# A change to a kernel

A Trainium2 kernel in raw Bass. Each change is traced through the code before it is run; then its result is given, and at the end why.

## The inputs

From the reference program:

~~~python
kernel_name = 'mk_prb_d2_jaxref_r8_0c3c84'
~~~

The reference program's inputs, by name, type and shape:

~~~text
L0_attn_x: float32 [8, 512, 128]
L0_attn_Q: float32 [64, 128, 16]
L0_attn_K: float32 [64, 128, 16]
L0_attn_V: float32 [64, 128, 16]
L0_attn_W: float32 [128, 64, 16]
L0_ffn_router_weight: float32 [32, 128]
L0_ffn_e_score_bias: float32 [32]
L0_ffn_gate_up_proj: float32 [32, 128, 128]
L0_ffn_down_proj: float32 [32, 128, 64]
L0_ffn_shared_gate_w: float32 [128, 128]
L0_ffn_shared_up_w: float32 [128, 128]
L0_ffn_shared_down_w: float32 [128, 128]
L1_attn_norm_w: float32 [128]
L1_attn_Wq: float32 [128, 128]
L1_attn_Wk: float32 [128, 64]
L1_attn_Wv: float32 [128, 64]
L1_attn_Wo: float32 [128, 128]
L1_attn_gate: float32 []
L1_attn_log_temperature: float32 []
L1_ffn_qweights: int32 [6, 128, 128]
L1_ffn_scales: float32 [6, 128, 8]
L1_ffn_biases: float32 [6, 128]
L1_ffn_lora_a: float32 [6, 32, 128]
L1_ffn_lora_b: float32 [6, 128, 32]
L1_ffn_ln_gamma: float32 [3, 128]
L1_ffn_ln_beta: float32 [3, 128]
~~~

## The kernel

This version passes the check below. Parts that the changes do not touch are left out, as marked.

~~~python
from contextlib import ExitStack
import concourse.bass as bass
from concourse import mybir
F32 = mybir.dt.float32
F32R = mybir.dt.float32r
BF16 = mybir.dt.bfloat16
I32 = mybir.dt.int32
U32 = mybir.dt.uint32
ACT = mybir.ActivationFunctionType
ALU = mybir.AluOpType
AX = mybir.AxisListType.X
P = 128
B, T, D = 8, 512, 128
TILES = T // P
H0, DQ = 16, 64
PAIRS = H0 // 2
E, I, TOPK = 32, 64, 6
UNITS = 1 + E // 2
H1, KV1, HD1 = 4, 2, 32
QKV1 = (H1 + 2 * KV1) * HD1
R, GROUP, NLIN = 32, 16, 6
BLOCKS = NLIN // 2
# ... lines 23 to 25 left out
NORM_MIN = 1e-12
NEG = -1e30
GONE = -3e38
TAKEN = 3e38
SCALE0 = (DQ / D) / DQ
OUT0 = 1.0 / H0
G = 4
ROUNDS0 = B * PAIRS
TT = B * TILES
LNS = 1 + BLOCKS
# ... lines 36 to 41 stand in the diff
def split_matmul(nc, out, lhs, rhs, start, stop, **kw):
    (lh, ll), (rh, rl) = lhs, rhs
    nc.tensor.matmul(out, lh, rh, start=start, stop=False, **kw)
    nc.tensor.matmul(out, lh, rl, start=False, stop=False, **kw)
    return nc.tensor.matmul(out, ll, rh, start=False, stop=stop, **kw)
class Chain:
    def __init__(self, eng, sem, base):
        self.eng, self.sem, self.base, self.n = eng, sem, base, 0
    def step(self, ins):
        ins.then_inc(self.sem, 1)
        self.n += 1
        self.eng.wait_ge(self.sem, self.base + self.n)
        return self
def build(nc, a, out_dram):
    with ExitStack() as ctx:
        def sb(name, shape, dt=F32):
            return ctx.enter_context(nc.sbuf_tensor(name, shape, dt))
        def sem(name):
            return ctx.enter_context(nc.semaphore(name))
        x_all = sb("x_all", [P, B, TILES, D])
        wraw = sb("wraw", [P, UNITS, 2 * P])
        wqkv_raw = wraw[:, 0:12, :].rearrange("p u n -> p (u n)")
        wqkv_hi = sb("wqkv_hi", [P, 3, PAIRS, P], F32R)
        wqkv_lo = sb("wqkv_lo", [P, 3, PAIRS, P], F32R)
        gu_hi = sb("gu_hi", [P, UNITS, 2 * P], F32R)
        gu_lo = sb("gu_lo", [P, UNITS, 2 * P], F32R)
        down = sb("down", [P, UNITS, D])
        w_out0 = sb("w_out0", [P, PAIRS, D])
        rw_raw = sb("rw_raw", [P, E])
        ebias = sb("ebias", [P, E])
        wqkv1 = sb("wqkv1", [P, QKV1])
        norm_w = sb("norm_w", [P, 1])
        wo1 = sb("wo1", [P, D])
        gate1 = sb("gate1", [P, 1])
        temp1 = sb("temp1", [P, 2])
        lin = sb("lin", [P, NLIN, D])
        la = sb("la", [R, NLIN, D])
        lb = sb("lb", [R, NLIN, D])
        bias_col = sb("bias_col", [P, NLIN])
        bias_row = sb("bias_row", [1, NLIN, D])
# ... lines 82 to 88 left out
        mhalf = sb("mhalf", [P, TT])
        stats = sb("stats", [P, TT, 6])
        mv = sb("mv", [P, TT, 2])
        var = sb("var", [P, TT])
        rstd = sb("rstd", [P, TT])
        xn = sb("xn", [P, TILES, D])
        xt_hi = sb("xt_hi", [P, T], F32R)
# ... lines 96 to 103 stand in the diff
        mneg = sb("mneg", [P, 2, TILES])
        rsum = sb("rsum", [P, 2, TILES])
        rinv = sb("rinv", [P, 2, TILES])
        probs = sb("probs", [P, 2 * HALF])
        pt = sb("pt", [P, 2, TILES, TILES, P])
        yt = sb("yt", [P, PAIRS, T])
        comb3 = sb("comb3", [P, TT, P], BF16)
        combt = sb("combt", [P, T], BF16)
        gst_hi = sb("gst_hi", [P, 2, 2 * P], F32R)
        gst_lo = sb("gst_lo", [P, 2, 2 * P], F32R)
        rsmall = sb("rsmall", [P, 2, TT])
        top8 = sb("top8", [P, TT, 8])
        mv_b = mv[:, :, :].rearrange("p (b t) s -> p b t s", t=TILES)
        rstd_b = rstd[:, :].rearrange("p (b t) -> p b t", t=TILES)
        comb3_b = comb3[:, :, :].rearrange("p (b t) e -> p b t e", t=TILES)
        flat_pt = pt[:, :, :, :, :].rearrange("p h j t q -> p (h j t q)")
        flat_yt = yt[:, :, :].rearrange("p n t -> p (n t)")
        qw = probs[:, 0:NLIN * D].rearrange("p (n d) -> p n d", n=NLIN).bitcast(I32)
        qs = probs[:, HALF:HALF + NLIN * D].rearrange("p (n d) -> p n d", n=NLIN)
        logits, rl, rexp, comb = (flat_yt[:, n * TT * E:(n + 1) * TT * E].rearrange("p (t e) -> p t e", e=E) for n in range(4))
        logits_b = logits.rearrange("p (b t) e -> p b t e", t=TILES)
        xn_setup = [flat_pt[:, s * T:(s + 1) * T].rearrange("p (t d) -> p t d", t=TILES) for s in range(2)]
# ... lines 126 to 131 stand in the diff
                flat_yt, wraw[:, :, :].rearrange("p u n -> p (u n)")]
        def rows(v):
            return v.rearrange("p (t n) -> p t n", t=TILES)
        xn1 = [rows(room[g][:, 0:T]) for g in range(G)]
        ht = [room[g][:, T:2 * T] for g in range(G)]
        gt = [room[g][:, 2 * T:3 * T] for g in range(G)]
        zn = [rows(room[g][:, 3 * T:4 * T]) for g in range(G)]
        qkv1 = [rows(room[g][:, 4 * T:6 * T]) for g in range(G)]
        kn1 = [rows(room[g][:, 6 * T:7 * T]) for g in range(G)]
        y1t = [room[g][:, 7 * T:8 * T] for g in range(G)]
        QK = (H1 + KV1) * HD1
        sq1 = [rows(room[g][:, 2 * T:2 * T + TILES * QK]) for g in range(G)]
        ss1 = sb("ss1", [P, G, TILES * (H1 + KV1)])
        rn1 = sb("rn1", [P, G, TILES * (H1 + KV1)])
        psum = ctx.enter_context(nc.psum_tensor("psum", [P, 8, 512], F32))
        bank = [psum[:, i, :] for i in range(8)]
        score_bank = bank[0:3]
        turn_bank = bank[3:5]
        Q0, Q1, Y = bank[5], bank[6], bank[7]
        ACC = Y
        UNIT_BANKS = [bank[0:3], [bank[3], bank[4], bank[6]]]
        x_loaded = sem("x_loaded")
        qkvw_loaded = sem("qkvw_loaded")
        guw_loaded = sem("guw_loaded")
        w_loaded = sem("w_loaded")
        const_ready = sem("const_ready")
        pool_setup = sem("pool_setup")
# ... lines 159 to 167 stand in the diff
        row_ready = sem("row_ready")
        tr_done = sem("tr_done")
        xt_hi_ready = sem("xt_hi_ready")
        xt_lo_ready = sem("xt_lo_ready")
        logits_done = sem("logits_done")
        rl_ready = sem("rl_ready")
        rexp_done = sem("rexp_done")
        comb_ready = sem("comb_ready")
# ... lines 176 to 186 stand in the diff
        exp_done = sem("exp_done")
        rinv_ready = sem("rinv_ready")
        normed = sem("normed")
        turned = sem("turned")
# ... lines 191 to 223 left out
        def wait_alone(eng, s, value):
            eng.wait_ge(s, value)
            eng.sem_inc(waits_over, 1)
# ... lines 227 to 231 left out
        def _(sp):
# ... lines 233 to 235 left out
            sp.dma_start(wqkv_raw, a["wqkv"]).then_inc(qkvw_loaded, 16)
            sp.wait_ge(lo_setup, 1)
            sp.dma_start(wraw[:, :, :], a["gu"]).then_inc(guw_loaded, 16)
            with sp.Fori(0, B) as b:
                dst = out_v[b, :, :, :]
                src = x_all[:, b, :, :]
                sp.wait_ge(rows_ready, b + (B + 1))
                sp.dma_start(dst, src).then_inc(stored, 16)
            sp.wait_ge(stored, 16 * B)
# ... lines 245 to 254 left out
        W_LOADS = 16 * len(small_loads)
        @block.gpsimd
        def _(pool):
            setup = Chain(pool, pool_setup, 0)
# ... lines 259 to 266 left out
            pool.memset(comb3[:, :, 3 * E:3 * E + 1], 1.0).then_inc(pool_setup, 1)
# ... lines 268 to 279 left out
            pool.memset(corr[:, :, E:E + 2], GONE).then_inc(const_ready, 1)
            pool.wait_ge(const_ready, 1)
            pool.wait_ge(var_ready, 1)
            for b in range(B):
                s = slice(b * TILES, (b + 1) * TILES)
                pool.tensor_tensor(rstd[:, s], var[:, s], mhalf[:, s], ALU.pow).then_inc(rstd_ready, 1)
            def stage_qk(n, p):
                pool.tensor_copy(wst_hi[:, :, :], wqkv_hi[:, 0:2, p, :]).then_inc(wst_ready, 1)
                pool.tensor_copy(wst_lo[:, :, :], wqkv_lo[:, 0:2, p, :]).then_inc(wst_ready, 1)
            def divide_by_sums(rnd):
                for c in range(NCH):
                    pool.wait_ge(rinv_ready, rnd * NCH + c + 1)
                    for h, t, _ in CHUNKS[c]:
                        w = P * (t + 1)
                        v = probs[:, h * HALF + PROB[t]:h * HALF + PROB[t] + w]
                        last = pool.tensor_tensor(v, v, rinv[:, h, SLOT[t]:SLOT[t] + 1].to_broadcast([P, w]), ALU.mult)
                    last.then_inc(normed, 1)
            def stage_gu(n, u, s):
                pool.tensor_copy(gst_hi[:, s, :], gu_hi[:, u, :]).then_inc(gst_ready, 1)
                pool.tensor_copy(gst_lo[:, s, :], gu_lo[:, u, :]).then_inc(gst_ready, 1)
            def stage_first(b):
                stage_qk(b * PAIRS, 0)
                wait_alone(pool, qk_done, (b * PAIRS + 1) * 2)
                stage_qk(b * PAIRS + 1, 1)
            def first_layer(b):
                with pool.Fori(0, PAIRS - 2) as p:
                    divide_by_sums(b * PAIRS + p)
                    wait_alone(pool, qk_done, (b * PAIRS + p) * 2 + 4)
                    stage_qk(b * PAIRS + p + 2, p + 2)
                for s in range(2):
                    divide_by_sums(b * PAIRS + PAIRS - 2 + s)
                    stage_gu(b * UNITS + s, s, s)
                wait_alone(pool, gu_done, b * UNITS + 1)
                stage_gu(b * UNITS + 2, 2, 0)
                with pool.Fori(0, (UNITS - 3) // 2) as i:
# ... lines 315 to 323 stand in the diff
            first_layer(B - 1)
            with pool.Fori(0, GROUPS) as q:
                n0 = q * G
                def inv_sqrt(n, g):
                    pool.wait_ge(var_ready, q * LNS * G + n + 2)
                    s = slice(g * TILES, (g + 1) * TILES)
                    pool.tensor_tensor(rstd[:, s], var[:, s], mhalf[:, s], ALU.pow).then_inc(rstd_ready, 1)
                for g in range(G):
                    inv_sqrt(g, g)
                for g in range(G):
                    s = slice(g * TILES, (g + 1) * TILES)
                    pool.wait_ge(ms_ready, n0 + g + 1)
                    pool.tensor_tensor(rsmall[:, 0, s], rsmall[:, 1, s], mhalf[:, s], ALU.pow).then_inc(rms_ready, 1)
                for i in range(STEPS):
# ... lines 338 to 341 left out
                    elif i < 2 * G:
                        g = i - G
                        wait_alone(pool, tr_done, n0 + (2 * B + g + 1))
                        pool.tensor_tensor(xn1[g], xn1[g], x_all[:, n0 + g, :, :], ALU.add).then_inc(xr_ready, 1)
# ... lines 346 to 348 left out
        def _(act):
            for dst, src in small_loads:
                act.dma_start(dst, src).then_inc(w_loaded, 16)
            act.wait_ge(qkvw_loaded, 16)
            act.activation(wqkv_hi[:, :, :, :].rearrange("p a b n -> p (a b n)"), wqkv_raw, ACT.Copy).then_inc(hi_setup, 1)
            with act.Fori(0, B // 2) as i:
# ... lines 355 to 375 stand in the diff
                    for h, t, o in CHUNKS[c]:
                        w = P * (t + 1)
                        s = slice(SLOT[t], SLOT[t] + 1)
                        last = act.activation(probs[:, h * HALF + PROB[t]:h * HALF + PROB[t] + w], score_bank[c % 3][:, o:o + w],
                                              ACT.Exp, bias=mneg[:, h, s], accum_out=rsum[:, h, s])
# ... lines 381 to 392 stand in the diff
                act.wait_ge(qk_done, n * 2 + 2)
                act.activation(qk_hi[:, 1, :], Q1, ACT.Copy).then_inc(qk_hi_ready, 1)
            def copy_y(n, dst):
                act.wait_ge(y_done, n + 1)
                act.activation(dst, Y, ACT.Copy).then_inc(y_ready, 1)
            def silu(n, s, wait_buffer):
                act.wait_ge(gu_done, n + 1)
                if wait_buffer:
                    act.wait_ge(hm_ready, n - 1)
# ... lines 402 to 425 stand in the diff
                silu(b * UNITS + 1, 1, False)
                silu(b * UNITS + 2, 0, True)
                with act.Fori(0, (UNITS - 3) // 2) as i:
                    for s in range(2):
                        silu(b * UNITS + i * 2 + (s + 3), (s + 1) % 2, True)
# ... lines 431 to 439 stand in the diff
            take_rows(B - 1)
            with act.Fori(0, GROUPS) as q:
                n0 = q * G
                for g in range(G):
                    act.wait_ge(row_ready, n0 + 2 * B + g + 1)
                    for t in range(TILES):
                        last = act.activation(gt[g][:, t * P:(t + 1) * P], xn1[g][:, t, :], ACT.Square,
                                              accum_out=rsmall[:, 0, g * TILES + t:g * TILES + t + 1])
                    last.then_inc(ssq_ready, 1)
                    act.wait_ge(tr_done, n0 + 2 * B + g + 1)
                    act.activation(ht[g], bank[g], ACT.Copy).then_inc(ht_ready, 1)
                for g in range(G):
                    act.wait_ge(qkv1_done, n0 + g + 1)
                    s = 4 + 2 * (g % 2)
                    act.activation(qkv1[g].rearrange("p t n -> p (t n)"), psum[:, s:s + 2, :].rearrange("p b n -> p (b n)"),
                                   ACT.Copy).then_inc(qkv1_ready, 1)
                def take_ffn(g):
                    act.wait_ge(ffn_done, n0 + g + 1)
                    act.activation(xn1[g].rearrange("p t d -> p (t d)"), bank[g], ACT.Copy).then_inc(ffn_ready, 1)
                for i in range(STEPS):
                    k, g = i // G, i % G
                    act.wait_ge(znt_done, n0 * BLOCKS + i + 1)
                    act.activation(gt[g], bank[4 + g], ACT.Gelu, scale=ln_g[:, k:k + 1], bias=ln_b[:, k:k + 1]).then_inc(gt_ready, 1)
# ... lines 463 to 467 left out
                split_qk(n0 + ROUNDS0, 1.0)
                for r in range(2 * G):
                    exps(n0 * 2 + ROUNDS0 + r, (lambda: take_rows1((r - 3) // 2)) if r % 2 == 1 and r > 1 else None)
                    if r % 2 == 1 and r < 2 * G - 1:
                        split_qk(n0 + ROUNDS0 + (r + 1) // 2, 1.0)
# ... lines 473 to 476 left out
        GROUP_LINKS = (2 * LNS + 4) * G
        @block.vector
        def _(dve):
            chain = Chain(dve, dve_chain, 0)
            dve.wait_ge(x_loaded, X_LOADS)
            for t in range(TT):
                last = dve.bn_stats(stats[:, t, :], x_all[:, t // TILES, t % TILES, :])
            chain.step(last)
            for t in range(TT):
                last = dve.bn_aggr(mv[:, t, :], stats[:, t, :])
            chain.step(last)
            dve.tensor_scalar(var[:, :], mv[:, :, 1], EPS, None, ALU.add).then_inc(var_ready, 1)
            def norm_rows(b, dst):
                for t in range(TILES):
                    last = dve.tensor_scalar(dst[:, t, :], x_all[:, b, t, :], mv_b[:, b, t, 0:1], rstd_b[:, b, t:t + 1],
                                             ALU.subtract, ALU.mult)
                last.then_inc(row_ready, 1)
# ... lines 494 to 555 stand in the diff
            def split_qk(n, scale):
                dve.wait_ge(qk_hi_ready, n * 2 + 1)
                dve.scalar_tensor_tensor(qk_lo[:, 0, :], Q0, scale, qk_hi[:, 0, :].bitcast(F32),
                                         ALU.mult, ALU.subtract).then_inc(qk_lo_ready, 1)
                dve.wait_ge(qk_hi_ready, n * 2 + 2)
                dve.tensor_tensor(qk_lo[:, 1, :], Q1, qk_hi[:, 1, :].bitcast(F32), ALU.subtract).then_inc(qk_lo_ready, 1)
            def take_turned(rnd, c):
                dve.wait_ge(turned, rnd * NCH + c + 1)
# ... lines 564 to 566 left out
            def row_maxima(rnd, c):
                dve.wait_ge(scored, rnd * NCH + c + 1)
                for h, t, o in CHUNKS[c]:
                    last = dve.tensor_reduce(mneg[:, h, SLOT[t]:SLOT[t] + 1], score_bank[c % 3][:, o:o + P * (t + 1)], AX, ALU.max, negate=True)
                last.then_inc(max_ready, 1)
            def invert_sums(rnd, c):
                dve.wait_ge(exp_done, rnd * NCH + c + 1)
# ... lines 574 to 579 stand in the diff
                    if turn is not None:
                        take_turned(turn, c)
                    if score is not None:
                        row_maxima(score, c)
                        if c >= LAG:
                            invert_sums(score, c - LAG)
                if score is not None:
                    for c in range(NCH - LAG, NCH):
                        invert_sums(score, c)
            def hidden(n, s, wait_buffer):
                dve.wait_ge(silu_done, n + 1)
                dve.tensor_tensor(sg[:, s, :], sg[:, s, :], UNIT_BANKS[s][1], ALU.mult).then_inc(su_done, 1)
# ... lines 592 to 594 left out
                dve.tensor_tensor(hm[:, s, :], sg[:, s, :], UNIT_BANKS[s][2], ALU.mult).then_inc(hm_ready, 1)
            def first_pair(b):
                split_xt(b)
                split_qk(b * PAIRS, SCALE0)
                attend(None, b * PAIRS)
                split_qk(b * PAIRS + 1, SCALE0)
            def first_layer(b, last=False):
                with dve.Fori(0, PAIRS - 2) as p:
                    pair = b * PAIRS + p
                    attend(pair, pair + 1)
                    split_qk(pair + 2, SCALE0)
                pair = b * PAIRS + PAIRS - 1
                attend(pair - 1, pair)
                attend(pair, None)
                for u in range(3):
                    hidden(b * UNITS + u, u % 2, b * UNITS + 1 if u == 2 else None)
                if not last:
                    wait_alone(dve, tr_done, b + (B + 1))
                    norm_rows(b + 1, xn)
# ... lines 614 to 621 stand in the diff
            first_layer(B - 1, last=True)
            setup_links = chain.n
            with dve.Fori(0, GROUPS) as q:
                n0 = q * G
                chain = Chain(dve, dve_chain, q * GROUP_LINKS + setup_links)
                def row_stats(n, g, src):
                    s = slice(g * TILES, (g + 1) * TILES)
                    for t in range(TILES):
                        last = dve.bn_stats(stats[:, g * TILES + t, :], src[:, t, :])
                    chain.step(last)
# ... lines 632 to 634 left out
                    chain.step(last)
                    dve.tensor_scalar(var[:, s], mv[:, s, 1], EPS, None, ALU.add).then_inc(var_ready, 1)
                def norm_rows1(n, g, src, dst, out_sem):
                    dve.wait_ge(rstd_ready, q * LNS * G + (B + n + 1))
                    for t in range(TILES):
                        k = g * TILES + t
                        last = dve.tensor_scalar(dst[:, t, :], src[:, t, :], mv[:, k, 0:1], rstd[:, k:k + 1],
                                                 ALU.subtract, ALU.mult)
                    last.then_inc(out_sem, 1)
                def scale_qkv(g):
                    dve.wait_ge(rms_ready, n0 + g + 1)
                    dve.wait_ge(qkv1_ready, n0 + g + 1)
                    rms = rsmall[:, 0, g * TILES:(g + 1) * TILES]
# ... lines 648 to 663 left out
                def add_hidden(i):
                    k, g = i // G, i % G
                    dve.wait_ge(f_done, n0 * (BLOCKS - 1) + i + 1)
                    dve.scalar_tensor_tensor(ht[g], bank[g], bias_col[:, 2 * k + 1:2 * k + 2], ht[g], ALU.add, ALU.add).then_inc(h_ready, 1)
                dve.wait_ge(rows_ready, n0 + B)
# ... lines 669 to 674 left out
                for g in range(G):
                    dve.wait_ge(ssq_ready, n0 + g + 1)
                    s = slice(g * TILES, (g + 1) * TILES)
                    dve.tensor_scalar(rsmall[:, 1, s], rsmall[:, 0, s], 1.0 / D, EPS_RMS, ALU.mult, ALU.add).then_inc(ms_ready, 1)
# ... lines 679 to 691 left out
                for r in range(2 * G + 1):
                    rnd = n0 * 2 + ROUNDS0 + r
                    attend(n0 * 2 + (ROUNDS0 + r - 1) if r else None, rnd if r < 2 * G else None)
                    if r % 2 == 1 and r < 2 * G - 1:
                        split_qk(n0 + ROUNDS0 + (r + 1) // 2, 1.0)
                assert chain.n == GROUP_LINKS, chain.n
        @block.tensor
        def _(pe):
# ... lines 700 to 705 left out
            pe.wait_ge(const_ready, 1)
            def turn_rows(b, s):
                pe.wait_ge(row_ready, b + 1)
                transpose_rows(bank[s], xn_setup[s]).then_inc(tr_done, 1)
            def router_logits(b, s):
                pe.wait_ge(xt_copied, b + 1)
                for t in range(TILES):
                    last = mm(bank[2 + s][:, t * E:(t + 1) * E], xt_setup[s][:, t * P:(t + 1) * P], rw_raw[:, :], start=True, stop=True)
# ... lines 714 to 716 left out
            with pe.Fori(0, B // 2 - 1) as i:
                for s in range(2):
                    router_logits(i * 2 + s, s)
                    turn_rows(i * 2 + (s + 2), s)
            router_logits(B - 2, 0)
# ... lines 722 to 744 stand in the diff
                sc = score_bank[c % 3]
                for i, (h, t, o) in enumerate(CHUNKS[c]):
                    r = head_rows[h]
                    w = P * (t + 1)
                    qs_, ks = slice(t * P, (t + 1) * P), slice(0, w)
                    split_matmul(nc, sc[:, o:o + w], (qk_hi[r, 0, qs_], qk_lo[r, 0, qs_]), (qk_hi[r, 1, ks], qk_lo[r, 1, ks]), i == 0, False, **K)
                    last = mm(sc[:, o + w - P:o + w], identb[:, :], causal[:, :], start=False, stop=True, **K)
                last.then_inc(scored, 1)
            def turn_chunk(rnd, c):
                pe.wait_ge(normed, rnd * NCH + c + 1)
                if c >= 2:
                    pe.wait_ge(pt_ready, rnd * NCH + (c - 1))
# ... lines 757 to 761 left out
            def attend(turn, score, head_rows, qk, first_round=False, middle=None, ahead=None):
                for c in range(NCH):
                    if turn is not None and not (c == 0 and ahead is not None):
                        turn_chunk(turn, c)
                    if score is not None:
                        if c == 0:
                            pe.wait_ge(qk_lo_ready, qk * 2 + 2)
                        score_chunk(score, c, head_rows, first_round)
                    if c == 0 and ahead is not None:
                        ahead()
                        turn_chunk(turn, c)
                    if c == 2 and middle is not None:
                        middle()
            def weigh_values(rnd, v, m, col0):
                pe.wait_ge(pt_ready, rnd * NCH + NCH)
                for k in range(TILES):
                    for h in range(2):
                        c = col0 + h * m
                        last = mm(Y[c:c + m, k * P:T], v(k, h), pt[:, h, k, k:TILES, :].rearrange("p t q -> p (t q)"),
                                  start=(k == 0), stop=(k == TILES - 1), tile_position=(0, c), **K)
                last.then_inc(y_done, 1)
            ROWS0 = [slice(0, DQ), slice(DQ, 2 * DQ)]
            def weigh_pair(n):
                pe.wait_ge(v_ready, n + 1)
                weigh_values(n, lambda k, h: v0[:, k, h * DQ:(h + 1) * DQ], DQ, 0)
            def project_unit(u, n, s, wait_bank):
# ... lines 788 to 790 left out
                for i in range(2):
                    split_matmul(nc, UNIT_BANKS[s][i], (gst_hi[:, s, i * P:(i + 1) * P], gst_lo[:, s, i * P:(i + 1) * P]),
                                 (xt_hi[:, :], xt_lo[:, :]), True, True)
# ... lines 794 to 799 left out
            def project_out(t):
                for p in range(PAIRS):
                    last = mm(ACC[:, t * P:(t + 1) * P], yt[:, p, t * P:(t + 1) * P], w_out0[:, p, :], start=False, stop=False, **K)
                return last
# ... lines 804 to 815 stand in the diff
                        pe.wait_ge(qk_lo_ready, b * PAIRS * 2 + 2)
                    score_chunk(b * PAIRS, c, ROWS0, True)
# ... lines 818 to 831 stand in the diff
                wait_alone(pe, combt_ready, b + 1)
                project_unit(0, b * UNITS, 0, False)
                for c in range(3, NCH):
                    turn_chunk(pair, c)
                weigh_pair(pair)
                project_unit(1, b * UNITS + 1, 1, False)
                pe.wait_ge(y_ready, pair + 1)
# ... lines 839 to 842 left out
                with pe.Fori(0, (UNITS - 3) // 2) as i:
                    for s in range(2):
                        n = b * UNITS + i * 2 + (s + 3)
                        project_unit(i * 2 + (s + 3), n, (s + 1) % 2, True)
# ... lines 847 to 873 stand in the diff
                    pe.wait_ge(row_ready, n0 + 2 * B + g + 1)
                    transpose_rows(bank[g], xn1[g]).then_inc(tr_done, 1)
                for g in range(G):
# ... lines 877 to 880 left out
                    o = psum[:, s:s + 2, :].rearrange("p b n -> p (b n)")
# ... lines 882 to 884 left out
                def turn_qk(g):
                    pe.wait_ge(qkn_ready, n0 + g + 1)
                    transpose_rows(Q0, qkv1[g][:, :, 0:H1 * HD1]).then_inc(qk_done, 1)
                    transpose_rows(Q1, kn1[g]).then_inc(qk_done, 1)
# ... lines 889 to 892 left out
                def ffn_in(i):
# ... lines 894 to 896 left out
                    mm(bank[g], ones[0:1, :], bias_row[0:1, 2 * k, :].unsqueeze(1).to_broadcast([1, TILES, D]), start=True, stop=False, **K)
                    for t in range(TILES):
                        last = mm(bank[g][:, t * P:(t + 1) * P], ht[g][:, t * P:(t + 1) * P], lin[:, 2 * k, :], start=False, stop=True, **K)
                    last.then_inc(lin_done, 1)
                def ffn_out(i):
                    k, g = i // G, i % G
                    pe.wait_ge(gt_ready, n0 * BLOCKS + i + 1)
                    if k < BLOCKS - 1:
                        mm(bank[g], lin[:, 2 * k + 1, :], gt[g], start=True, stop=True).then_inc(f_done, 1)
# ... lines 906 to 915 left out
                for i in range(STEPS + 2):
# ... lines 917 to 920 left out
                    if 1 <= i <= STEPS:
                        pe.wait_ge(zn_ready, n0 * BLOCKS + i)
                        transpose_rows(bank[4 + (i - 1) % G], zn[(i - 1) % G]).then_inc(znt_done, 1)
# ... lines 924 to 934 left out
                for r in range(2 * G):
# ... lines 936 to 940 left out
                    if odd and r < 2 * G - 1:
                        if r > 1:
                            pe.wait_ge(rows_ready, n0 + (B + (r - 1) // 2))
# ... lines 944 to 994 left out
~~~

## The check

Each version is built for the chip and then run in the instruction-level simulator with its race detector on. The run must end, and the outputs must be finite and agree with the reference within bounds. A version can fail by a data race, a semaphore race, a deadlock, NaN or inf, wrong values, a read of memory that it has not written, or a refusal by the build. The simulator fills memory that was never written with NaN and refuses most reads of bytes that still belong to an earlier tile.

## Change 1, to the kernel above

~~~diff
--- before.py
+++ after.py
@@ -36,6 +36,8 @@
 STEPS = BLOCKS * G
 CHUNKS = [[(0, 3, 0)], [(1, 3, 0)], [(0, 2, 0), (0, 0, 384)], [(1, 2, 0), (1, 0, 384)], [(0, 1, 0)], [(1, 1, 0)]]
 NCH = len(CHUNKS)
+VHALVES = H0 * DQ // 512
+FILLS = TILES * VHALVES
 SLOT = {3: 0, 2: 1, 0: 2, 1: 3}
 PROB = {3: 0, 2: 512, 0: 896, 1: 1024}
 HALF = 1280
@@ -96,8 +98,6 @@
         xt_lo = sb("xt_lo", [P, T], F32R)
         wst_hi = sb("wst_hi", [P, 2, P], F32R)
         wst_lo = sb("wst_lo", [P, 2, P], F32R)
-        wv_hi = sb("wv_hi", [P, P], F32R)
-        wv_lo = sb("wv_lo", [P, P], F32R)
         qk_hi = sb("qk_hi", [P, 2, T], F32R)
         qk_lo = sb("qk_lo", [P, 2, T], F32R)
         v0 = sb("v0", [P, TILES, P])
@@ -126,6 +126,9 @@
         xt_setup = [flat_pt[:, (2 + s) * T:(3 + s) * T] for s in range(2)]
         corr = flat_pt[:, 4 * T:4 * T + TT * (E + 2)].rearrange("p (t e) -> p t e", e=E + 2)
         left = flat_pt[:, 0:TT * (E + 2)].rearrange("p (t e) -> p t e", e=E + 2)
+        lora = flat_pt[:, 4 * T + TT * (E + 2):4 * T + TT * (E + 2) + NLIN * D]
+        v_all = wraw[:, :, :].rearrange("p u n -> p (u n)")[:, 0:TILES * H0 * DQ].rearrange("p (t n) -> p t n", t=TILES)
+        v_pairs = v_all.rearrange("p t (n m) -> p t n m", m=P)
         sg = probs[:, 0:2 * T].rearrange("p (s t) -> p s t", s=2)
         hm = probs[:, 2 * T:4 * T].rearrange("p (s t) -> p s t", s=2)
         room = [gu_hi[:, :, :].bitcast(F32).rearrange("p u n -> p (u n)"), gu_lo[:, :, :].bitcast(F32).rearrange("p u n -> p (u n)"),
@@ -159,9 +162,10 @@
         hi_setup = sem("hi_setup")
         lo_setup = sem("lo_setup")
         xt_copied = sem("xt_copied")
-        dve_setup = sem("dve_setup")
         act_setup = sem("act_setup")
         lora_done = sem("lora_done")
+        lora_taken = sem("lora_taken")
+        lin_ready = sem("lin_ready")
         dve_chain = sem("dve_chain")
         var_ready = sem("var_ready")
         rstd_ready = sem("rstd_ready")
@@ -176,11 +180,11 @@
         combt_done = sem("combt_done")
         combt_ready = sem("combt_ready")
         wst_ready = sem("wst_ready")
-        wv_ready = sem("wv_ready")
         qk_done = sem("qk_done")
         qk_hi_ready = sem("qk_hi_ready")
         qk_lo_ready = sem("qk_lo_ready")
         v_done = sem("v_done")
+        v_taken = sem("v_taken")
         v_ready = sem("v_ready")
         scored = sem("scored")
         max_ready = sem("max_ready")
@@ -315,9 +319,20 @@
                     for s in range(2):
                         wait_alone(pool, gu_done, b * UNITS + i * 2 + s + 2)
                         stage_gu(b * UNITS + i * 2 + s + 3, i * 2 + (s + 3), (s + 1) % 2)
+            pool.wait_ge(lo_setup, 1)
+            stage_qk(0, 0)
+            pool.wait_ge(w_loaded, W_LOADS)
+            setup.step(pool.tensor_copy(lin[:, :, :], qw))
+            setup.step(pool.tensor_scalar(lin[:, :, :], lin[:, :, :], 1.0 / 7.5, -1.0, ALU.mult, ALU.add))
+            setup.step(pool.tensor_tensor(lin[:, :, :], lin[:, :, :], qs, ALU.mult))
+            pool.wait_ge(hi_setup, 2)
+            pool.tensor_tensor(gu_lo[:, :, :], wraw[:, :, :], gu_hi[:, :, :].bitcast(F32), ALU.subtract).then_inc(lo_setup, 1)
+            pool.wait_ge(lora_taken, 2)
+            pool.tensor_tensor(lin[:, :, :].rearrange("p i o -> p (i o)"), lin[:, :, :].rearrange("p i o -> p (i o)"), lora,
+                               ALU.add).then_inc(lin_ready, 1)
+            pool.wait_ge(qk_done, 2)
+            stage_qk(1, 1)
             pool.wait_ge(lo_setup, 2)
-            pool.wait_ge(hi_setup, 2)
-            stage_first(0)
             with pool.Fori(0, B - 1) as b:
                 first_layer(b)
                 stage_first(b + 1)
@@ -355,21 +370,19 @@
                 for s in range(2):
                     act.wait_ge(tr_done, i * 2 + s + 1)
                     act.activation(xt_setup[s], bank[s], ACT.Copy).then_inc(xt_copied, 1)
-            act.wait_ge(guw_loaded, 16)
-            act.activation(gu_hi[:, :, :], wraw[:, :, :], ACT.Copy).then_inc(hi_setup, 1)
-            act.wait_ge(rl_ready, 1)
-            act.activation(rexp, rl, ACT.Exp).then_inc(rexp_done, 1)
             act.wait_ge(w_loaded, W_LOADS)
             act.activation(w_out0[:, :, :], w_out0[:, :, :], ACT.Copy, scale=OUT0).then_inc(act_setup, 1)
             act.activation(wqkv1[:, :], wqkv1[:, :], ACT.Copy, scale=norm_w[:, 0:1]).then_inc(act_setup, 1)
             act.activation(wo1[:, :], wo1[:, :], ACT.Copy, scale=gate1[:, 0:1]).then_inc(act_setup, 1)
             act.activation(temp1[:, 1:2], temp1[:, 0:1], ACT.Exp).then_inc(act_setup, 1)
+            act.wait_ge(lora_done, 1)
+            act.activation(lora[:, 0:512], bank[6], ACT.Copy).then_inc(lora_taken, 1)
+            act.activation(lora[:, 512:NLIN * D], bank[7][:, 0:NLIN * D - 512], ACT.Copy).then_inc(lora_taken, 1)
+            act.wait_ge(guw_loaded, 16)
+            act.activation(gu_hi[:, :, :], wraw[:, :, :], ACT.Copy).then_inc(hi_setup, 1)
             def copy_xt(n):
                 act.wait_ge(tr_done, n + (B + 1))
                 act.activation(xt_hi[:, :], Q0, ACT.Copy).then_inc(xt_hi_ready, 1)
-            def stage_v(p):
-                act.activation(wv_hi[:, :], wqkv_hi[:, 2, p, :], ACT.Copy).then_inc(wv_ready, 1)
-                act.activation(wv_lo[:, :], wqkv_lo[:, 2, p, :], ACT.Copy).then_inc(wv_ready, 1)
             def exps(rnd, middle=None):
                 for c in range(NCH):
                     act.wait_ge(max_ready, rnd * NCH + c + 1)
@@ -381,12 +394,13 @@
                     last.then_inc(exp_done, 1)
                     if c == 2 and middle is not None:
                         middle()
-            def values(n, p):
-                copy_v(n)
-                stage_v(p)
-            def copy_v(n):
-                act.wait_ge(v_done, n + 1)
-                act.activation(v0[:, :, :].rearrange("p t n -> p (t n)"), Q0, ACT.Copy).then_inc(v_ready, 1)
+            def take_values(b):
+                for f in range(FILLS):
+                    t, half = f // VHALVES, f % VHALVES
+                    act.wait_ge(v_done, b * FILLS + f + 1)
+                    act.activation(v_all[:, t, half * 512:(half + 1) * 512], bank[3 + f % 2], ACT.Copy).then_inc(v_taken, 1)
+            def stage_v(n, p):
+                act.activation(v0[:, :, :], v_pairs[:, :, p, :], ACT.Copy).then_inc(v_ready, 1)
             def split_qk(n, scale):
                 act.wait_ge(qk_done, n * 2 + 1)
                 act.activation(qk_hi[:, 0, :], Q0, ACT.Copy, scale=scale).then_inc(qk_hi_ready, 1)
@@ -402,24 +416,26 @@
                 act.activation(sg[:, s, :], UNIT_BANKS[s][0], ACT.Silu).then_inc(silu_done, 1)
             def store_rows(n, src):
                 act.activation(x_all[:, n, :, :].rearrange("p t d -> p (t d)"), src, ACT.Copy).then_inc(rows_ready, 1)
-            def first_pair(b):
-                copy_xt(b)
-                split_qk(b * PAIRS, SCALE0)
+            def copy_combt(b):
                 act.wait_ge(combt_done, b + 1)
                 act.activation(combt[:, :], bank[4].bitcast(BF16)[:, 0:T], ACT.Copy).then_inc(combt_ready, 1)
-                stage_v(0)
+            def first_pair(b):
+                take_values(b)
+                act.wait_ge(v_taken, b * FILLS + FILLS)
+                stage_v(b * PAIRS, 0)
                 exps(b * PAIRS)
                 split_qk(b * PAIRS + 1, SCALE0)
             def first_layer(b):
                 with act.Fori(0, PAIRS - 2) as p:
                     pair = b * PAIRS + p
-                    exps(pair + 1, lambda: values(pair, p + 1))
+                    exps(pair + 1)
                     split_qk(pair + 2, SCALE0)
                     copy_y(pair, yt[:, p, :])
+                    stage_v(pair + 1, p + 1)
                 pair = b * PAIRS + PAIRS - 1
-                exps(pair, lambda: values(pair - 1, PAIRS - 1))
+                exps(pair)
                 copy_y(pair - 1, yt[:, PAIRS - 2, :])
-                copy_v(pair)
+                stage_v(pair, PAIRS - 1)
                 act.wait_ge(turned, pair * NCH + NCH)
                 silu(b * UNITS, 0, False)
                 copy_y(pair, yt[:, PAIRS - 1, :])
@@ -431,9 +447,19 @@
             def take_rows(b):
                 act.wait_ge(acc_done, b + 1)
                 store_rows(b, ACC)
+            copy_xt(0)
+            act.wait_ge(rl_ready, 1)
+            act.activation(rexp, rl, ACT.Exp).then_inc(rexp_done, 1)
+            split_qk(0, SCALE0)
+            act.wait_ge(lo_setup, 2)
+            act.wait_ge(lin_ready, 1)
             first_pair(0)
+            copy_combt(0)
             with act.Fori(0, B - 1) as b:
                 first_layer(b)
+                copy_xt(b + 1)
+                split_qk((b + 1) * PAIRS, SCALE0)
+                copy_combt(b + 1)
                 first_pair(b + 1)
                 take_rows(b)
             first_layer(B - 1)
@@ -494,62 +520,6 @@
             def take_logits(b, s):
                 dve.wait_ge(logits_done, b + 1)
                 dve.tensor_copy(logits_b[:, b, :, :], bank[2 + s][:, 0:TILES * E].rearrange("p (t e) -> p t e", e=E)).then_inc(dve_chain, 1)
-            for s in range(2):
-                dve.wait_ge(rstd_ready, s + 1)
-                norm_rows(s, xn_setup[s])
-            dve.wait_ge(hi_setup, 1)
-            dve.tensor_tensor(wqkv_lo[:, :, :, :].rearrange("p a b n -> p (a b n)"), wqkv_raw,
-                              wqkv_hi[:, :, :, :].rearrange("p a b n -> p (a b n)").bitcast(F32), ALU.subtract).then_inc(lo_setup, 1)
-            dve.wait_ge(rstd_ready, B)
-            with dve.Fori(0, B // 2 - 1) as i:
-                for s in range(2):
-                    take_logits(i * 2 + s, s)
-                    norm_rows(i * 2 + (s + 2), xn_setup[s])
-            for s in range(2):
-                take_logits(B - 2 + s, s)
-            chain.n += B
-            dve.wait_ge(dve_chain, chain.n)
-            def over_experts(v):
-                return v.unsqueeze(2).to_broadcast([P, TT, E])
-            sm, ri = rsmall[:, 0, :], rsmall[:, 1, :]
-            chain.step(dve.tensor_reduce(sm, logits, AX, ALU.max, negate=True))
-            dve.tensor_tensor(rl, logits, over_experts(sm), ALU.add).then_inc(rl_ready, 1)
-            dve.wait_ge(hi_setup, 2)
-            dve.tensor_tensor(gu_lo[:, :, :], wraw[:, :, :], gu_hi[:, :, :].bitcast(F32), ALU.subtract).then_inc(lo_setup, 1)
-            dve.wait_ge(w_loaded, W_LOADS)
-            dve.wait_ge(rexp_done, 1)
-            chain.step(dve.tensor_reduce(sm, rexp, AX, ALU.add))
-            chain.step(dve.reciprocal(ri, sm))
-            chain.step(dve.tensor_tensor(rl, rexp, over_experts(ri), ALU.mult))
-            chain.step(dve.tensor_tensor(corr[:, :, 0:E], rl, ebias[:, :].unsqueeze(1).to_broadcast([P, TT, E]), ALU.add))
-            for t in range(TT):
-                last = dve.max(top8[:, t, :], corr[:, t, 0:E])
-            chain.step(last)
-            chain.step(dve.memset(top8[:, :, TOPK:8], GONE))
-            dve.wait_ge(const_ready, 1)
-            for t in range(TT):
-                last = dve.match_replace(left[:, t, :], top8[:, t, :], corr[:, t, :], TAKEN)
-            chain.step(last)
-            chain.step(dve.tensor_tensor(comb, left[:, :, 0:E], corr[:, :, 0:E], ALU.not_equal))
-            chain.step(dve.tensor_tensor(comb, comb, rl, ALU.mult))
-            chain.step(dve.tensor_reduce(sm, comb, AX, ALU.add))
-            chain.step(dve.tensor_scalar(sm, sm, NORM_MIN, None, ALU.max))
-            chain.step(dve.reciprocal(ri, sm))
-            chain.step(dve.tensor_tensor(comb, comb, over_experts(ri), ALU.mult))
-            chain.step(dve.tensor_copy(comb3[:, :, 0:E], comb))
-            chain.step(dve.tensor_tensor(comb, comb, comb3[:, :, 0:E], ALU.subtract))
-            chain.step(dve.tensor_copy(comb3[:, :, E:2 * E], comb))
-            dve.tensor_tensor(comb3[:, :, 2 * E:3 * E], comb, comb3[:, :, E:2 * E], ALU.subtract).then_inc(comb_ready, 1)
-            dve.tensor_copy(lin[:, :, :], qw).then_inc(dve_setup, 1)
-            dve.wait_ge(dve_setup, 1)
-            dve.tensor_scalar(lin[:, :, :], lin[:, :, :], 1.0 / 7.5, -1.0, ALU.mult, ALU.add).then_inc(dve_setup, 1)
-            dve.wait_ge(dve_setup, 2)
-            dve.tensor_tensor(lin[:, :, :], lin[:, :, :], qs, ALU.mult).then_inc(dve_setup, 1)
-            dve.wait_ge(dve_setup, 3)
-            dve.wait_ge(lora_done, 1)
-            lin_v = lin[:, :, :].rearrange("p i o -> p (i o)")
-            dve.tensor_tensor(lin_v[:, 0:512], lin_v[:, 0:512], bank[4], ALU.add).then_inc(dve_setup, 1)
-            dve.tensor_tensor(lin_v[:, 512:768], lin_v[:, 512:768], bank[5][:, 0:256], ALU.add).then_inc(dve_setup, 1)
             def split_xt(b):
                 dve.wait_ge(xt_hi_ready, b + 1)
                 dve.tensor_tensor(xt_lo[:, :], Q0, xt_hi[:, :].bitcast(F32), ALU.subtract).then_inc(xt_lo_ready, 1)
@@ -574,6 +544,61 @@
                 h, s = CHUNKS[c][0][0], SLOT[CHUNKS[c][0][1]]
                 s = slice(s, s + len(CHUNKS[c]))
                 dve.reciprocal(rinv[:, h, s], rsum[:, h, s]).then_inc(rinv_ready, 1)
+            for s in range(2):
+                dve.wait_ge(rstd_ready, s + 1)
+                norm_rows(s, xn_setup[s])
+            dve.wait_ge(hi_setup, 1)
+            dve.tensor_tensor(wqkv_lo[:, :, :, :].rearrange("p a b n -> p (a b n)"), wqkv_raw,
+                              wqkv_hi[:, :, :, :].rearrange("p a b n -> p (a b n)").bitcast(F32), ALU.subtract).then_inc(lo_setup, 1)
+            dve.wait_ge(rstd_ready, B)
+            with dve.Fori(0, B // 2 - 1) as i:
+                for s in range(2):
+                    take_logits(i * 2 + s, s)
+                    norm_rows(i * 2 + (s + 2), xn_setup[s])
+            for s in range(2):
+                take_logits(B - 2 + s, s)
+            chain.n += B
+            dve.wait_ge(dve_chain, chain.n)
+            norm_rows(0, xn)
+            def over_experts(v):
+                return v.unsqueeze(2).to_broadcast([P, TT, E])
+            sm, ri = rsmall[:, 0, :], rsmall[:, 1, :]
+            chain.step(dve.tensor_reduce(sm, logits, AX, ALU.max, negate=True))
+            dve.tensor_tensor(rl, logits, over_experts(sm), ALU.add).then_inc(rl_ready, 1)
+            split_xt(0)
+            dve.wait_ge(rexp_done, 1)
+            chain.step(dve.tensor_reduce(sm, rexp, AX, ALU.add))
+            chain.step(dve.reciprocal(ri, sm))
+            split_qk(0, SCALE0)
+            chain.step(dve.tensor_tensor(rl, rexp, over_experts(ri), ALU.mult))
+            dve.wait_ge(w_loaded, W_LOADS)
+            chain.step(dve.tensor_tensor(corr[:, :, 0:E], rl, ebias[:, :].unsqueeze(1).to_broadcast([P, TT, E]), ALU.add))
+            for t in range(TT):
+                last = dve.max(top8[:, t, :], corr[:, t, 0:E])
+            chain.step(last)
+            for c in range(3):
+                row_maxima(0, c)
+            chain.step(dve.memset(top8[:, :, TOPK:8], GONE))
+            dve.wait_ge(const_ready, 1)
+            for t in range(TT):
+                last = dve.match_replace(left[:, t, :], top8[:, t, :], corr[:, t, :], TAKEN)
+            chain.step(last)
+            for c in range(3):
+                row_maxima(0, c + 3)
+                invert_sums(0, c)
+            chain.step(dve.tensor_tensor(comb, left[:, :, 0:E], corr[:, :, 0:E], ALU.not_equal))
+            chain.step(dve.tensor_tensor(comb, comb, rl, ALU.mult))
+            chain.step(dve.tensor_reduce(sm, comb, AX, ALU.add))
+            chain.step(dve.tensor_scalar(sm, sm, NORM_MIN, None, ALU.max))
+            chain.step(dve.reciprocal(ri, sm))
+            chain.step(dve.tensor_tensor(comb, comb, over_experts(ri), ALU.mult))
+            for c in range(3, NCH):
+                invert_sums(0, c)
+            split_qk(1, SCALE0)
+            chain.step(dve.tensor_copy(comb3[:, :, 0:E], comb))
+            chain.step(dve.tensor_tensor(comb, comb, comb3[:, :, 0:E], ALU.subtract))
+            chain.step(dve.tensor_copy(comb3[:, :, E:2 * E], comb))
+            dve.tensor_tensor(comb3[:, :, 2 * E:3 * E], comb, comb3[:, :, E:2 * E], ALU.subtract).then_inc(comb_ready, 1)
             LAG = 2
             def attend(turn, score):
                 for c in range(NCH):
@@ -614,8 +639,6 @@
                 with dve.Fori(0, (UNITS - 3) // 2) as i:
                     for s in range(2):
                         hidden(b * UNITS + i * 2 + (s + 3), (s + 1) % 2, b * UNITS + i * 2 + (s + 2))
-            norm_rows(0, xn)
-            first_pair(0)
             with dve.Fori(0, B - 1) as b:
                 first_layer(b)
                 first_pair(b + 1)
@@ -722,23 +745,24 @@
             router_logits(B - 1, 1)
             pe.wait_ge(w_loaded, W_LOADS)
             for i in range(NLIN):
-                o = psum[:, 4:6, :].rearrange("p b n -> p (b n)")[:, i * D:(i + 1) * D]
+                o = psum[:, 6:8, :].rearrange("p b n -> p (b n)")[:, i * D:(i + 1) * D]
                 last = mm(o, la[:, i, :], lb[:, i, :], start=True, stop=True)
             last.then_inc(lora_done, 1)
-            pe.wait_ge(act_setup, 4)
-            pe.wait_ge(comb_ready, 1)
-            pe.wait_ge(dve_setup, 5)
-            pe.wait_ge(lo_setup, 2)
+            pe.wait_ge(lora_taken, 2)
             def project_qk(n):
                 pe.wait_ge(wst_ready, n * 2 + 2)
                 for i, rb in enumerate((Q0, Q1)):
                     split_matmul(nc, rb, (wst_hi[:, i, :], wst_lo[:, i, :]), (xt_hi[:, :], xt_lo[:, :]), True, True).then_inc(qk_done, 1)
-            def project_v(n):
-                pe.wait_ge(wv_ready, n * 2 + 2)
-                for t in range(TILES):
-                    c = slice(t * P, (t + 1) * P)
-                    last = split_matmul(nc, Q0[:, c], (xt_hi[:, c], xt_lo[:, c]), (wv_hi[:, :], wv_lo[:, :]), True, True)
-                last.then_inc(v_done, 1)
+            def project_values(b):
+                for f in range(FILLS):
+                    t, half = f // VHALVES, f % VHALVES
+                    if f >= 2:
+                        pe.wait_ge(v_taken, b * FILLS + f - 1)
+                    elif f == 1 and not isinstance(b, int):
+                        pe.wait_ge(combt_ready, b + 1)
+                    c, n = slice(t * P, (t + 1) * P), PAIRS // VHALVES
+                    w = [v[:, 2, half * n:(half + 1) * n, :].rearrange("p n m -> p (n m)") for v in (wqkv_hi, wqkv_lo)]
+                    split_matmul(nc, bank[3 + f % 2], (xt_hi[:, c], xt_lo[:, c]), w, True, True).then_inc(v_done, 1)
             def score_chunk(rnd, c, head_rows, first_round):
                 if c >= 3 or not first_round:
                     pe.wait_ge(exp_done, rnd * NCH + (c - 2))
@@ -804,12 +828,14 @@
             def first_rows(b):
                 pe.wait_ge(row_ready, b + (B + 1))
                 transpose_rows(Q0, xn).then_inc(tr_done, 1)
-            def first_projection(b):
+            def turn_weights(b):
                 for t in range(TILES):
                     last = nc.tensor.transpose(bank[4].bitcast(BF16)[:, t * P:(t + 1) * P], comb3_b[:, b, t, :], identb[:, :])
                 last.then_inc(combt_done, 1)
+            def first_projections(b):
                 pe.wait_ge(xt_lo_ready, b + 1)
                 project_qk(b * PAIRS)
+                project_values(b)
             def first_scores(b, chunks):
                 for c in chunks:
                     if c == 0:
@@ -818,14 +844,12 @@
             def first_layer(b):
                 with pe.Fori(0, PAIRS - 2) as p:
                     pair = b * PAIRS + p
-                    attend(pair, pair + 1, ROWS0, pair + 1, middle=lambda: project_v(pair))
-                    wait_alone(pe, v_ready, pair + 1)
+                    attend(pair, pair + 1, ROWS0, pair + 1)
                     project_qk(pair + 2)
                     weigh_pair(pair)
                 pair = b * PAIRS + PAIRS - 1
-                attend(pair - 1, pair, ROWS0, pair, middle=lambda: project_v(pair - 1))
+                attend(pair - 1, pair, ROWS0, pair)
                 weigh_pair(pair - 1)
-                project_v(pair)
                 for c in range(3):
                     turn_chunk(pair, c)
                 wait_alone(pe, exp_done, pair * NCH + NCH)
@@ -847,27 +871,34 @@
                         unit_down(i * 2 + (s + 2), n - 1, s % 2)
             def last_unit(b):
                 unit_down(UNITS - 1, b * UNITS + UNITS - 1, (UNITS - 1) % 2)
+            pe.wait_ge(lo_setup, 1)
             first_rows(0)
-            first_projection(0)
+            first_projections(0)
             first_scores(0, range(NCH))
             project_qk(1)
+            pe.wait_ge(comb_ready, 1)
+            pe.wait_ge(v_taken, FILLS)
+            turn_weights(0)
+            pe.wait_ge(act_setup, 4)
             with pe.Fori(0, B - 1) as b:
                 first_layer(b)
                 first_rows(b + 1)
                 project_out(0)
                 last_unit(b)
-                first_projection(b + 1)
+                turn_weights(b + 1)
+                first_projections(b + 1)
+                first_scores(b + 1, range(3))
                 project_out(1)
-                first_scores(b + 1, range(3))
-                project_out(2)
                 first_scores(b + 1, range(3, NCH))
                 project_qk((b + 1) * PAIRS + 1)
+                project_out(2)
                 project_out(3).then_inc(acc_done, 1)
             first_layer(B - 1)
             last_unit(B - 1)
             for t in range(TILES):
                 last = project_out(t)
             last.then_inc(acc_done, 1)
+            pe.wait_ge(lin_ready, 1)
             with pe.Fori(0, GROUPS) as q:
                 n0 = q * G
                 for g in range(G):
~~~

### Trace

1. The hunks in order:
   - Constants VHALVES = 16*64//512 = 2 and FILLS = 8 are added.
   - wv_hi and wv_lo are removed.
   - Views are added: lora (on pt), v_all and v_pairs (on wraw).
   - Semaphores: dve_setup and wv_ready go; lora_taken, lin_ready and v_taken come.
   - Pool takes over the lin dequantisation and gu_lo, and stages pair 0 earlier.
   - ACT copies lora from banks 6 and 7. `take_values` fills v_all from banks 3 and 4, and `stage_v` copies v0 out of v_all. combt moves to `copy_combt`.
   - DVE interleaves the router with attention round 0 of row 0.
   - PE puts lora in banks 6 and 7, adds `project_values`, and splits `turn_weights` from the projections. The prologue and the loop order change.

2. Extents. flat_pt holds 2*4*4*128 = 4096 floats. lora starts at 2048 + 32*34 = 3136 and ends at 3904, past corr and inside the tensor. v_all needs 4*1024 = 4096 of wraw's 17*256 = 4352. lora is 512 + 256 = 768 wide, matching NLIN*D. Each value fill is 512 fp32, one bank. Everything fits.

3. Could v_all overwrite raw gate weights still being read? ACT reads wraw for gu_hi itself, and Pool reads it for gu_lo, then increments lo_setup to 2. ACT runs `act.wait_ge(lo_setup, 2)` before `first_pair(0)`, so the first v_all write follows both reads. qw and qs lie in probs, and Pool has read them before lin_ready; `act.wait_ge(lin_ready, 1)` stands before `exps(0)`. Both aliases are covered.

4. lo_setup now has two incrementers. Pool's increment follows `pool.wait_ge(hi_setup, 2)`, which follows guw_loaded, which SP starts only after lo_setup reaches 1. The order is fixed, and value 1 always means wqkv_lo. The added `setup.step` calls depend on the chain's count after lines 268 to 279, which are left out.

5. Does the prologue deadlock?
   - PE: lora, wait lora_taken 2, `first_rows(0)` on row_ready 9. DVE issues `norm_rows(0, xn)` after the logits.
   - ACT `copy_xt(0)` waits tr_done 9, then does rexp, for which rl_ready already came. DVE `split_xt(0)` precedes its rexp_done wait.
   - `project_qk(0)` needs wst_ready 2, which Pool gives after lo_setup 1. ACT `split_qk(0)` then runs, and lin_ready needs only lora_taken and hi_setup. Pool's `pool.wait_ge(qk_done, 2)` comes after lin_ready, so there is no cycle.
   - Scores 0 to 2, maxima 0 to 2, exps, then scores 3 to 5 on exp_done 1 to 3 agree with the DVE order. DVE's `split_qk(1)` precedes comb_ready, and PE waits for comb_ready only after `project_qk(1)`.

   Nothing waits in a circle.

6. Banks in `project_values(0)`. Bank 3 last held router logits. DVE read them before row_ready 9, which PE awaited. Bank 4 has no visible earlier user now that lora left it. Fill 2 waits v_taken 1, and fill 7 waits v_taken 6, so each bank is emptied before reuse. For later rows, fill 1 waits combt_ready, so ACT has read combt from bank 4 first. `turn_weights(0)` waits v_taken 8. These accesses are ordered.

7. v0 and Y. The old `wait_alone(pe, v_ready, pair + 1)` is gone. `stage_v(pair + 1, p + 1)` follows `copy_y(pair, ...)`, which waited y_done, so v0 is not overwritten early. Does `weigh_pair` of the next row's first pair overwrite ACC before `take_rows(b)` reads it? PE's score chunk 3 of the following round waits for that round's first exp_done, and ACT issues those exps after `take_rows(b)`. `weigh_pair` comes later on PE, so Y is safe.

8. What happens to bank 4 after `turn_weights(0)`? PE transposes comb3 into bank 4 and increments combt_done. ACT reads it in `act.activation(combt[:, :], bank[4].bitcast(BF16)[:, 0:T], ACT.Copy)`, now in `copy_combt(0)`, after all of `first_pair(0)`: after `exps(0)` and after `split_qk(1)`. Formerly this read preceded `exps(b * PAIRS)`, so any wait on normed for round 0 covered it.

   PE next passes `pe.wait_ge(act_setup, 4)`, long met, and enters `first_layer(0)` with `attend(0, 1, ...)`. The waits are:
   - c = 0, turn: normed 1, from Pool after DVE's invert of chunk 0, from `exps(0)`.
   - c = 0, score of round 1: qk_lo_ready 4, from DVE after ACT's `split_qk(1)`; exp_done 6 - 2 = 4, from `exps(0)`.
   - c = 1, turn: normed 2, again from `exps(0)`. `if c >= 2` skips the pt_ready wait.

   turn_bank is `bank[3:5]`. The destination line in 757 to 761 is left out, but the pt_ready wait starting at c = 2 with value c - 1 shows two alternating banks, so bank 4 is a destination at c = 0 or c = 1.

9. Does any wait in step 8 cover ACT's combt copy? Every ACT-derived value there comes from an instruction issued before `copy_combt(0)`. The first PE wait that needs a later ACT instruction is score chunk 3 of round 1, exp_done 7, which is after the bank 4 write. combt_ready is waited on only at the tail of `first_layer`, and the fill 1 wait is skipped for row 0 by `not isinstance(b, int)`. Nothing orders ACT's read with PE's write.

   The Trainium skill's PSUM page makes a TensorE write and a ScalarE read on one bank and quadrant at once an error, and engines run independently unless a semaphore joins them. By then `exps(0)` and DVE's inverts are finished (comb_ready follows `invert_sums(0, 5)`), so PE may have only one score chunk between combt_done and its write.

10. Later rows: combt_ready is taken inside `project_values`, well before the turns. In the second phase, lin is guarded by `pe.wait_ge(lin_ready, 1)`, and wraw as room[3] is rewritten after rows_ready, which follows the last `stage_v` on ACT.

11. The forecast rests on row 0. ACT's read of combt from bank 4 and PE's transposes of attention round 0 into the same bank have no ordering wait between them. That is met early in the first pass and does not depend on left-out setup. Even where the copy happens to finish first, the two accesses stay unordered, which the race detector should report.

Verdict before the run: it fails with a data race (chance of passing: 18 in 100).

### Result

The version failed with a data race.

~~~text
PsumBankConflict: PSUM bank conflict (core 0): PE WRITE(psum) and the earlier Activation READ(psum) both use PSUM bank 4, partitions 0-31, and nothing orders them: the earlier instruction is Activation instruction #63 and engine PE is only synchronized with Activation instructions through #62.
Prior Instruction I-969 : ACT Activation wait:S[combt_done]>=1 out=[dt.bfloat16@combt_set:[[512, 128], [1, 512]]] in=[dt.bfloat16@psum_set+4096:[[8192, 128], [1, 512]], 0, 1, 0] func=ActivationFunctionType.Copy  update:S[combt_ready]++1
Current Instruction I-4141 :  PE Matmult wait:S[normed]>=R[PE_tmp_4138] out=[dt.float32@psum_set+2048:[[4096, 128], [1, 128]]] in=[dt.float32@ident_set:[[128, 128], [1, 128]], dt.float32@probs_set+1280:[[2560, 128], [1, 128]]] start_tensor_calc=True stop_tensor_calc=True is_transpose=True tile_size=(128, 128) tile_position=(0, 0) 
~~~

## Trying a fix

Step 9 found this fault. I-969, Activation instruction #63, is the combt copy of `copy_combt(0)`, reading bank 4; I-4141 is PE's transpose into bank 4. Its normed wait synchronizes PE only through #62, so PE needs a combt_ready wait first.

~~~diff
--- before.py
+++ after.py
@@ -880,4 +880,5 @@
             pe.wait_ge(v_taken, FILLS)
             turn_weights(0)
+            pe.wait_ge(combt_ready, 1)
             pe.wait_ge(act_setup, 4)
             with pe.Fori(0, B - 1) as b:
~~~

Value 1 of combt_ready comes from the row 0 copy, so PE cannot turn into bank 4 before the read ends. ACT needs only earlier PE work and combt_done 1 to reach it, so no cycle forms. Later rows already take this wait in fill 1 of `project_values`, before their turns. The main risk is a second fault in later rows or the second phase that the stopped run did not reach. Chance of passing: 85 in 100.

The patched version passed the check.

The run confirms that this wait was enough in the simulator; the patched version was not run on a chip. It cures the fault. The wait stands earlier than it must: chunk 0's turn and round 1's score chunk 0 now follow the copy, though chunk 1's turn is the first that needs it. The forecast's "ACT needs only earlier PE work and combt_done 1" is false: `exps(0)` also waits for DVE's max_ready, and `first_pair(0)` stands behind Pool's lin_ready. No cycle forms, since none of these needs PE to pass the added wait. The sentence that the normed wait synchronizes PE through #62 names the wrong wait: normed for round 0 follows only `exps(0)`, while PE is joined to ACT's `split_qk(1)`, the work just before the copy, by comb_ready 1 and again by qk_lo_ready 4.

## Why change 1 failed

The rule comes from the message and the Trainium skill's PSUM page: a TensorE write and a ScalarE read on one bank and quadrant at once raise an error and spoil the read. Before the change the copy stood ahead of `exps(b * PAIRS)`, so round 0's normed wait covered it. A run on a chip could meet the same collision; none was made.

The trace in hindsight. The forecast before the first run was right. Steps 8 and 9 decided it.

Step 5, "lin_ready needs only lora_taken and hi_setup": Pool also passes `pool.wait_ge(lo_setup, 1)` and `pool.wait_ge(w_loaded, W_LOADS)` first; neither makes a cycle. The same step's "rl_ready already came" is not ensured: DVE issues `rl` after `norm_rows(0, xn)`, and nothing orders it before tr_done 9. It needs nothing from ACT's `copy_xt(0)`, so ACT may wait there but no cycle forms.

Step 9, "only one score chunk between combt_done and its write": the write is chunk 1's, so `turn_chunk` of chunk 0 comes between as well.

Step 8's "c = 0 or c = 1" rested on left-out lines. The message settles c = 1: I-4141 reads probs at element 1280 = HALF, which is head 1 with `PROB[3]` = 0. Step 4 left the Pool chain's base open, and the patched version's pass shows that the simulator found no fault there.

To carry over. When a PSUM evacuation is moved later on its engine, recheck each later access to that bank by another engine: waits that covered the old place may rest on work now issued before the copy. Check the first trip separately where a loop's guard is skipped for it.
